# A change to a kernel

A Trainium2 kernel in raw Bass. Each change is traced through the code before it is run; then its result is given, and at the end why.

## The inputs

From the reference program:

~~~python
kernel_name = 'mk_macaron_d2_jaxref_r8_925d19'
~~~

The reference program's inputs, by name, type and shape:

~~~text
L0_attn_X: float32 [2, 1024, 128]
L0_attn_W_KQV: float32 [384, 128]
L0_attn_W_O: float32 [128, 128]
L0_ffn_weight_q: int8 [128, 128]
L0_ffn_weight_scale: float32 [128]
L0_ffn_bias: float32 [128]
L1_attn_w_q: float32 [16, 64, 128]
L1_attn_w_k: float32 [16, 64, 128]
L1_attn_w_v: float32 [16, 64, 128]
L1_attn_w_o: float32 [1024, 128]
L1_ffn_w_gate: int32 [384, 128]
L1_ffn_w_up: int32 [384, 128]
L1_ffn_w_down: int32 [128, 384]
~~~

## The kernel

This version passes the check below. Parts that the changes do not touch are left out, as marked.

~~~python
from contextlib import ExitStack
import concourse.bass as bass
from concourse import mybir
ALU = mybir.AluOpType
ACT = mybir.ActivationFunctionType
AX = mybir.AxisListType
F32 = mybir.dt.float32
BF16 = mybir.dt.bfloat16
F16 = mybir.dt.float16
I32 = mybir.dt.int32
I64 = mybir.dt.int64
P = 128
B = 2
S = 1024
T = S // P
H = 16
D0 = P // H
D1 = 64
HID = 384
HC = HID // P
SLOTS = 8
GH = 4
G = B * H // GH
GB = H // GH
SHIFT_TOP, SHIFT_LOW = 2.0**14, 2.0**3
QK_BOUND = 4096.0
NP = H // 2
LN_EPS = 1e-5
Q_EPS = 1e-6
MAGIC = 1.5 * 2.0**23
SCALE0 = float(D0) ** -0.5
SCALE1 = float(D1) ** -0.5
W_SCALE = 1.0 / 127.0
RING = 3
Q_PARTS = (0, 0, 1, 1, 0, 2)
K_PARTS = (0, 1, 0, 1, 2, 0)
SHIFT_SLOT = 6
def plan_units():
    units = []
    def int_ffn(s):
        for b in range(B):
            units.append((("turn", s, b), "A"))
            units.append((("mm", s, b), "V"))
    def gated_ffn(s):
        for b in range(B):
            units.append((("turn", s, b), "A"))
            for c in range(HC):
                units.append((("up", s, b, c), "AV"))
            units.append((("mm", s, b), "V"))
# ... lines 50 to 65 left out
UNITS = plan_units()
UNIT_AT = {key: n for n, (key, _) in enumerate(UNITS)}
def filled(key):
    return UNIT_AT[key] + 1
def read_by(engine, n):
    return sum(engine in who for _, who in UNITS[: n + 1])
def grouped(widths, heads):
    steps = []
    for t, w in widths:
        n = min(heads, 1 if w > 512 else 2 if w > 256 else 4)
        steps += [(t, j, n) for j in range(0, heads, n)]
    return steps
MAX_WIDTHS = [(t, (t + 1) * P) for t in range(T)]
EXP_WIDTHS = [(t, (T - t) * P) for t in range(T)]
MAX_STEPS, EXP_STEPS = grouped(MAX_WIDTHS, GH), grouped(EXP_WIDTHS, GH)
PAIR_MAXES, PAIR_EXPS = grouped(MAX_WIDTHS, 2), grouped(EXP_WIDTHS, 2)
KT_AT = (4, 10)
AHEAD = 2
def group_steps(exps, maxes, turn_after):
    steps = []
    due = list(MAX_STEPS) if maxes else []
# ... lines 87 to 101 left out
PROJ_AT = {3: "proj_q", 5: "proj_k", 12: "proj_v"}
MAX_FROM, MAX_EACH = 6,2
def pair_steps(exps, maxes, project):
    steps = []
    due = [("max", 1, m, "V") for m in PAIR_MAXES] if maxes else []
# ... lines 107 to 123 left out
    def __init__(self, steps, times=1, after=None):
        self.steps, self.times = steps, times
        self.before = after
        self.n0 = after.n0 + after.times * len(after.steps) if after else 0
        self.c0 = {e: (after.c0[e] + after.times * after.reads(e)) if after else 0 for e in "AV"}
        assert times == 1 or len(steps) % RING == 0
    def reads(self, e, upto=None):
        return sum(s[-1] == e for s in self.steps[:upto])
    def filled(self, k, i):
        return self.n0 + k + 1 + i * len(self.steps)
    def read(self, e, k, i):
        return self.c0[e] + self.reads(e, k + 1) + i * self.reads(e)
    def bank(self, k):
        return 2 * ((self.n0 + k) % RING)
# ... lines 138 to 150 left out
SETS = 3
GROUP_FIRST = Turn(
# ... lines 153 to 156 left out
GROUP_LOOP = Turn(SETS * group_steps(True, True, True), (G - 2) // SETS, GROUP_FIRST)
GROUP_LAST = Turn(group_steps(True, True, False) + group_steps(True, False, False), 1, GROUP_LOOP)
PAIR_FIRST = Turn(
# ... lines 160 to 162 left out
def pair_turns():
    turns, after = [], PAIR_FIRST
    for b in range(B):
        loop = Turn(SETS * pair_steps(True, True, True), (NP - 2) // SETS, after)
        ends = b == B - 1
        last = Turn(pair_steps(True, True, not ends) + pair_steps(True, not ends, not ends)
                    + [("wo", 0, None, "V")], 1, loop)
        turns.append((loop, last))
        after = last
    return turns
PAIR_TURNS = pair_turns()
def macaron_block_kernel(nc, x, w_kqv, w_o0, w_int, w_scale, bias, w_q, w_k, w_v, w_o1, w_gate, w_up,
                         w_down, ident, mask_q, mask_k, head_mask, rope_cos, rope_sin, out):
    ctx = ExitStack()
    with ctx:
        def sb(name, shape, dt=F32):
            return ctx.enter_context(nc.sbuf_tensor(name, shape, dt))
        def sem(name):
            return ctx.enter_context(nc.semaphore(name))
        X = sb("X", [P, B, T, P])
        work = sb("work", [P, 2, B, T, P])
        D = work[:, 0]
        W = work[:, 1]
        XQ = sb("XQ", [P, B, T, P], BF16)
        XQT = sb("XQT", [P, B, S], BF16)
        XT = sb("XT", [P, B, S])
        ffn_h = sb("ffn_h", [P, HC, S])
        big = sb("big", [P, 16384])
        Pr = sb("Pr", [P, 2, GH, S])
# ... lines 192 to 194 left out
        OT = sb("OT", [P, S])
# ... lines 196 to 210 left out
        bias_s = sb("bias_s", [P, P])
# ... lines 212 to 228 left out
        KT = [kt_01[:, 0], kt_01[:, 1], kt_2]
        QT = ffn_h[:, 0].bitcast(BF16).rearrange("p (n s) -> p n s", n=2)
# ... lines 231 to 233 left out
        VS = [vs_01[:, 0], vs_01[:, 1], XQ[:, :, :, :].rearrange("p b t c -> p (b t c)").bitcast(F32).rearrange(
# ... lines 235 to 239 left out
        YT = big[:, 8192:16384].rearrange("p (n s) -> p n s", n=NP)
# ... lines 241 to 244 left out
        V1 = [ffn_h[:, r].rearrange("p (t c) -> p t c", t=T) for r in range(SETS)]
# ... lines 246 to 252 left out
        R = prf[:, 4096:5120].rearrange("p (t c) -> p t c", t=4)
# ... lines 254 to 258 left out
        ps = ctx.enter_context(nc.psum_tensor("ps", [P, 8, 512], F32))
        def banks(b, n):
            return ps[:, b:b + n, :].rearrange("p a c -> p (a c)")
        def ubank(key):
            return 4 * (UNIT_AT[key] % 2)
# ... lines 264 to 267 left out
        norm_ready = sem("norm_ready")
        pe_unit, act_unit, dve_unit = sem("pe_unit"), sem("act_unit"), sem("dve_unit")
        split_done, dups_done, slots_set = sem("split_done"), sem("dups_done"), sem("slots_set")
        ring_filled, ring_act, ring_dve = sem("ring_filled"), sem("ring_act"), sem("ring_dve")
        ring_read = {"A": ring_act, "V": ring_dve}
        shift_ready, acts_laid = sem("shift_ready"), sem("acts_laid")
        v_staged, vs_set = sem("v_staged"), sem("vs_set")
        pv0, acc0_saved = sem("pv0"), sem("acc0_saved")
        pv1, acc1_saved = sem("pv1"), sem("acc1_saved")
        rows_set, w_staged = sem("rows_set"), sem("w_staged")
        bias_added = sem("bias_added")
        wmax_ready, scale_ready, w_scaled = sem("wmax_ready"), sem("scale_ready"), sem("w_scaled")
        high_done, low_done, copy_done = sem("high_done"), sem("low_done"), sem("copy_done")
        shift1_ready = sem("shift1_ready")
        summed = sem("summed")
        y_done = sem("y_done")
        dve_step = sem("dve_step")
# ... lines 285 to 290 left out
        def _(sp):
            for b in range(B):
                sp.dma_start(X[:, b], x_v[:, b]).then_inc(x_in[b], 16)
            sp.dma_start(wkqv_s[:], w_kqv).then_inc(w_in, 16)
            sp.dma_start(cosT, rope_cos).then_inc(w_in, 16)
            sp.dma_start(sinT, rope_sin).then_inc(w_in, 16)
            sp.dma_start(raw_gu[:, 0, :], w_gate).then_inc(w_in, 16)
            sp.dma_start(raw_gu[:, 1, :], w_up).then_inc(w_in, 16)
            sp.dma_start(raw_d, w_down.rearrange("(n p) c -> p n c", p=P)).then_inc(w_in, 16)
            sp.dma_start(wo0_s[:], w_o0).then_inc(w_in, 16)
            for n, w in enumerate((w_q, w_k, w_v)):
                sp.dma_start(wqkv1[:, n, :], w).then_inc(w_in, 16)
            sp.dma_start(wo1_s[:], w_o1.rearrange("(n p) c -> p n c", p=P)).then_inc(w_in, 16)
            for b in range(B):
                sp.wait_ge(dve_unit, read_by("V", UNIT_AT[("mm", 5, b)]))
                sp.dma_start(o_v[:, b], X[:, b]).then_inc(out_done, 16)
            sp.wait_ge(out_done, 16 * B)
        K_LOADS, W_LOADS = 7, 11
        FREE = 2
        START = 1
        @block.gpsimd
        def _(pool):
            g = nc.gpsimd
            def add_bias(s):
                for b in range(B):
                    pool.wait_ge(norm_ready, B * s + b + 1)
                    g.tensor_tensor(X[:, b], X[:, b], bias_s[:].unsqueeze(1).to_broadcast([P, T, P]),
                                    ALU.add).then_inc(bias_added, 1)
            g.memset(Qs[:, :, :, 6:8, :].rearrange("p n t s c -> p (n t) (s c)"), 0.0)
            g.memset(Ks[:, :, :, 6:8, :].rearrange("p n t s c -> p (n t) (s c)"), 0.0).then_inc(slots_set, 1)
            g.memset(vs_01[:], 0.0).then_inc(vs_set, 1)
            pool.wait_ge(slots_set, 1)
            g.memset(Ks[:, :, :, SHIFT_SLOT, :].rearrange("p n t (h d) -> p (n t) h d", h=2)[:, :, :, 0:3],
                     1.0).then_inc(slots_set, 1)
            add_bias(0)
            pool.wait_ge(pe_unit, filled(("turn", 0, B - 1)))
            g.memset(VS[2], 0.0).then_inc(vs_set, 1)
            pool.wait_ge(vs_set, 2)
            for r in range(SETS):
                g.memset(VS[r][:, :, :, D0:D0 + 1].rearrange("p t h c -> p (t h) c"), 1.0).then_inc(vs_set, 1)
            pool.wait_ge(vs_set, 2 + SETS)
            pool.wait_ge(act_unit, read_by("A", UNIT_AT[("qkv", B - 1, 1)]))
            for group in range(G):
                if group >= SETS:
                    pool.wait_ge(pv0, T * (group - SETS + 1) + FREE)
                g.tensor_copy(VS[group % SETS][:, :, :, 0:D0],
                              V0[:, group].rearrange("p t (h d) -> p t h d", h=GH)).then_inc(v_staged, 1)
            pool.wait_ge(ring_filled, GROUP_LAST.filled(len(GROUP_LAST.steps) - 1, 0))
            add_bias(2)
            pool.wait_ge(bias_added, 2 * B)
            for r in range(SETS):
                if r == SETS - 1:
                    pool.wait_ge(pe_unit, filled(("turn", 4, B - 1)))
                g.memset(Q2[r][D1:P], 0.0)
                g.memset(K2[r][D1:P], 0.0).then_inc(rows_set, 1)
                pool.wait_ge(rows_set, 3 * r + 1)
                g.memset(K2[r][D1:D1 + 2], SHIFT_LOW).then_inc(rows_set, 1)
                pool.wait_ge(rows_set, 3 * r + 2)
                g.memset(K2[r][D1:D1 + 1], SHIFT_TOP).then_inc(rows_set, 1)
                pool.wait_ge(rows_set, 3 * r + 3)
            def stage_weights(n, r):
                g.tensor_copy(ws1[:, r], wqkv1[:, 0:2, bass.ds(n * P, P)]).then_inc(w_staged, 1)
            def low_parts(first, start):
                r, pair = first % SETS, first + start
                for n, (low, high) in enumerate(((Q2[r][0:D1], Q1[r]), (K1[r][D1:P], K1[r]))):
                    pool.wait_ge(high_done, 2 * pair + n + 1)
                    for head in range(2):
                        rows = slice(head * D1, (head + 1) * D1)
                        if n or head or first:
                            pool.wait_ge(low_done, 4 * pair + 2 * n + head)
                        if n and head:
                            pool.wait_ge(copy_done, 2 * pair + 2)
                        g.tensor_tensor(low[:, head], qk_raw[rows, n], high[rows, head],
                                        ALU.subtract).then_inc(low_done, 1)
            def pair_turn(turn, i, first, start):
                done = 0
                for k, (kind, h, arg, reader) in enumerate(turn.steps):
                    pair = first + start + done
                    if kind == "exp":
                        t, j, n = arg
                        if (t, j) == (0, 0) and first + done + 2 < B * NP:
                            pool.wait_ge(low_done, 4 * (pair + 2))
                            stage_weights((first + done + 2) % NP + start, (first + done + 2) % SETS)
                            pool.wait_ge(w_staged, pair + 3)
                        elif (t, j) == (0, 0):
                            pool.wait_ge(low_done, 4 * B * NP)
                        if t and j + n == 2:
                            pool.wait_ge(ring_act, turn.read("A", k, i))
                            pool.wait_ge(summed, (T - 1) * pair + t - 1 + START)
                            total = Psum[(first + done) % SETS][:, :, t * P:]
                            g.tensor_tensor(total, total, Pr1[(t - 1) % 3][:, :, 0:(T - t) * P], ALU.add).then_inc(summed, 1)
                    if turn is PAIR_FIRST and kind == "proj_v":
                        low_parts(first + h, 0)
                    if kind == "sums" and first + done + 2 < B * NP:
                        pool.wait_ge(summed, (T - 1) * (pair + 1) + START)
                        low_parts(first + done + 2, start)
                    if kind == "sums":
                        done += 1
            pool.wait_ge(w_scaled, 1)
            pool.wait_ge(rows_set, 3 * SETS)
            stage_weights(0, 0)
            stage_weights(1, 1)
            pool.wait_ge(w_staged, 2)
            pair_turn(PAIR_FIRST, 0, -1, 0)
            for b, (loop, last) in enumerate(PAIR_TURNS):
# ... lines 396 to 399 left out
        def _(act):
            a = nc.scalar
            for dst, src in ((id_s[:], ident), (raw_int, w_int), (wsc_s[:], w_scale), (bias_s[:], bias),
                             (raw_masks[:, 0], mask_q), (raw_masks[:, 1], mask_k), (hm_s[:], head_mask)):
                act.dma_start(dst, src).then_inc(k_in, 16)
            def unit(key):
                act.wait_ge(pe_unit, filled(key))
            def ln_square(s, b):
                act.wait_ge(centred, B * s + b + 1)
                a.activation(W[:, b], D[:, b], ACT.Square).then_inc(squared, 1)
            def ln_root(s, b):
                act.wait_ge(var_ready, B * s + b + 1)
                a.activation(stats[:, 3, b, :], stats[:, 2, b, :], ACT.Sqrt).then_inc(sd_ready, 1)
            def turned(s, b, dst, bf=False):
                key = ("turn", s, b)
                unit(key)
                src = banks(ubank(key), 1).bitcast(BF16) if bf else banks(ubank(key), 2)
                a.activation(dst, src, ACT.Copy).then_inc(act_unit, 1)
            def norm(s):
                for b in range(B):
                    ln_square(s, b)
                for b in range(B):
                    ln_root(s, b)
            def gated(s):
                norm(s)
                for b in range(B):
                    turned(s, b, XT[:, b])
                    for c in range(HC):
                        key = ("up", s, b, c)
                        unit(key)
                        last = ("up", s, b, c - 2) if c >= 2 else ("up", s, b - 1, c + 1) if b else None
                        if last:
                            act.wait_ge(dve_unit, read_by("V", UNIT_AT[last]))
                        a.activation(ffn_g[:, c % 2 if b == 0 else (c + 1) % 2], banks(ubank(key), 2),
                                     ACT.Silu).then_inc(act_unit, 1)
# ... lines 435 to 440 left out
            def copy_values(b, half):
                key = ("qkv", b, half)
                unit(key)
                src = ps[:, ubank(key):ubank(key) + 4, 2 * P:3 * P]
                a.activation(V0[:, b * GB:(b + 1) * GB, 4 * half:4 * half + 4, :].rearrange("p g t c -> p t g c"),
                             src.rearrange("p t (g c) -> p t g c", g=GB), ACT.Copy).then_inc(act_unit, 1)
            def copy_parts(b, half):
                act.wait_ge(split_done, 2 * b + half + 1)
                for stack, parts in ((Qs, Q_PARTS), (Ks, K_PARTS)):
                    for slot, part in enumerate(parts):
                        if slot != parts.index(part):
                            view = stack[:, b * NP:(b + 1) * NP, 4 * half:4 * half + 4]
                            ins = a.activation(view[:, :, :, slot, :], view[:, :, :, parts.index(part), :],
                                               ACT.Copy)
                ins.then_inc(dups_done, 1)
# ... lines 456 to 461 left out
            def group_turn(turn, i, g0):
                base, par = g0
                done = 0
                for k, (kind, ahead, arg, reader) in enumerate(turn.steps):
                    if kind == "heads":
                        done += 1
                        continue
                    if reader != "A":
                        continue
                    slot = banks(turn.bank(k), 2)
                    r = (par + done + ahead) % SETS
                    if kind == "k":
                        act.wait_ge(ring_filled, turn.filled(k, i))
                        for hh in range(2):
                            ins = a.activation(KT[r][:, 2 * arg + hh], slot.bitcast(BF16)[:, 0:S], ACT.Copy,
                                               scale=hm_s[:, hh:hh + 1])
                        ins.then_inc(ring_act, 1)
                    if kind == "exp":
                        t, j, n = arg
                        w = (T - t) * P
                        if j == 0:
                            act.wait_ge(pv0, T * (base + done) + t + 1)
                        act.wait_ge(ring_filled, turn.filled(k, i))
                        src = slot.rearrange("p (n c) -> p n c", n=n)[:, :, 0:w]
                        a.activation(Pr[:, t % 2, j:j + n, 0:w], src, ACT.Exp, scale=SCALE0).then_inc(ring_act, 1)
                        if t == T - 1:
                            act.wait_ge(pv0, T * (base + done + 1) + FREE)
                            a.activation(OT[:], banks(6, 2), ACT.Copy).then_inc(acc0_saved, 1)
# ... lines 490 to 512 left out
            def pair_turn(turn, i, first, start):
                done = 0
                for k, (kind, h, arg, reader) in enumerate(turn.steps):
                    slot = banks(turn.bank(k), 2)
                    if kind in ("proj_q", "proj_k"):
                        n, pair = int(kind == "proj_k"), first + start + done + h
                        if first + done + h > 0:
                            act.wait_ge(low_done, 4 * pair - 2 + 2 * n)
                        act.wait_ge(ring_filled, turn.filled(k, i))
                        a.activation(qk_raw[:, n], slot, ACT.Copy).then_inc(ring_act, 1)
                    if kind == "proj_v":
                        act.wait_ge(ring_filled, turn.filled(k, i))
                        a.activation(V1[(first + done + h) % SETS], slot.rearrange("p (t c) -> p t c", t=T),
                                     ACT.Copy).then_inc(ring_act, 1)
                    if kind == "shift":
                        act.wait_ge(ring_filled, turn.filled(k, i))
                        a.activation(Q2[(first + done + 1) % SETS][D1:D1 + 2, h],
                                     slot.bitcast(F16)[D1:D1 + 2, 0:S], ACT.Copy).then_inc(ring_act, 1)
                    if kind == "exp":
                        t, j, n = arg
                        w, pair = (T - t) * P, first + start + done
                        if j == 0 and (t == 1 or t > 3):
                            behind = max(t - 3, 0)
                            act.wait_ge(pv1, T * pair + behind + (t > 1) + START)
                            act.wait_ge(summed, (T - 1) * pair + behind + START)
                        act.wait_ge(ring_filled, turn.filled(k, i))
                        dst = Pr1[(t - 1) % 3] if t else Psum[(first + done) % SETS]
                        a.activation(dst[:, j:j + n, 0:w], slot.rearrange("p (n c) -> p n c", n=n)[:, :, 0:w],
                                     ACT.Exp, scale=exp_scale[:, 0:1]).then_inc(ring_act, 1)
                        if t == T - 1:
                            act.wait_ge(pv1, T * (pair + 1) + START)
                            act.wait_ge(y_done, pair + START)
                            a.activation(y_raw[:], banks(6, 2), ACT.Copy).then_inc(acc1_saved, 1)
                    if kind == "sums":
                        act.wait_ge(ring_filled, turn.filled(k, i))
                        a.activation(sums_s, slot, ACT.Copy).then_inc(ring_act, 1)
                        done += 1
# ... lines 550 to 556 left out
        def _(dve):
            v = nc.vector
            steps = [0, None, 0]
            def link(ins):
                ins.then_inc(dve_step, 1)
                steps[0] += 1
                dve.wait_ge(dve_step, steps[0] if steps[1] is None else steps[0] + steps[1] * steps[2])
            def small(ap):
                return ap.unsqueeze(2).to_broadcast([P, T, P])
# ... lines 566 to 569 left out
            def centre(s, b):
                if s == 0:
                    dve.wait_ge(x_in[b], 16)
                link(v.reduce_sum(stats[:, 0, b, :], X[:, b], AX.X))
                link(v.tensor_scalar(stats[:, 1, b, :], stats[:, 0, b, :], 1.0 / P, None, ALU.mult))
                v.tensor_tensor(D[:, b], X[:, b], small(stats[:, 1, b, :]), ALU.subtract).then_inc(centred, 1)
            def variance(s, b):
                dve.wait_ge(squared, B * s + b + 1)
                link(v.reduce_sum(stats[:, 0, b, :], W[:, b], AX.X))
                v.tensor_scalar(stats[:, 2, b, :], stats[:, 0, b, :], 1.0 / P, LN_EPS, ALU.mult,
                                ALU.add).then_inc(var_ready, 1)
            def normalise(s, b):
                dve.wait_ge(sd_ready, B * s + b + 1)
                r, t, var = stats[:, 4, b, :], stats[:, 5, b, :], stats[:, 2, b, :]
                link(v.reciprocal(r, stats[:, 3, b, :]))
                link(v.tensor_tensor(t, r, r, ALU.mult))
                link(v.tensor_tensor(t, t, var, ALU.mult))
                link(v.tensor_scalar(t, t, -0.5, 1.5, ALU.mult, ALU.add))
                link(v.tensor_tensor(r, r, t, ALU.mult))
                return v.tensor_tensor(D[:, b], D[:, b], small(r), ALU.mult)
            def norm(s, to_turn=True):
                for b in range(B):
                    centre(s, b)
                for b in range(B):
                    variance(s, b)
                for b in range(B):
                    ins = normalise(s, b)
                    if to_turn:
                        ins.then_inc(norm_ready, 1)
                    else:
                        link(ins)
            def prepare():
                dve.wait_ge(k_in, 16 * K_LOADS)
                v.tensor_copy(idb_s[:], id_s[:])
                v.tensor_copy(idh_s[:], id_s[:])
                v.tensor_copy(mq_s[:], raw_masks[:, 0])
                v.tensor_copy(mk_s[:], raw_masks[:, 1])
                v.tensor_copy(wint_s[:], raw_int.bitcast(I32).rearrange("p (c two) -> p c two", two=2)[:, :, 0]).then_inc(wprep, 1)
                v.tensor_scalar(wsc_s[:], wsc_s[:], 0.5, None, ALU.mult)
                link(v.tensor_scalar(bias_s[:], bias_s[:], 0.5, None, ALU.mult))
            def int_ffn(s):
# ... lines 611 to 613 left out
                for b in range(B):
# ... lines 615 to 619 left out
                    link(v.tensor_scalar(W[:, b], W[:, b], MAGIC, MAGIC, ALU.add, ALU.subtract))
                    v.tensor_scalar(XQ[:, b], W[:, b], 127.0, -128.0, ALU.min, ALU.max).then_inc(norm_ready, 1)
                for b in range(B):
                    key = ("mm", s, b)
                    dve.wait_ge(pe_unit, filled(key))
                    acc = banks(ubank(key), 2).rearrange("p (t c) -> p t c", t=T)
                    for t in range(T):
                        ins = v.scalar_tensor_tensor(W[:, b, t], acc[:, t], stats[:, 7, b, t:t + 1], wsc_s[:],
                                                     ALU.mult, ALU.mult)
                    ins.then_inc(dve_unit, 1)
                    dve.wait_ge(dve_unit, read_by("V", UNIT_AT[key]))
                    dve.wait_ge(bias_added, B * (s // 2) + b + 1)
                    link(v.tensor_tensor(X[:, b], X[:, b], W[:, b], ALU.add))
            def add_to_x(key, b, factor):
                dve.wait_ge(pe_unit, filled(key))
                acc = banks(ubank(key), 2).rearrange("p (t c) -> p t c", t=T)
                v.scalar_tensor_tensor(X[:, b], acc, factor, X[:, b], ALU.mult, ALU.add).then_inc(dve_unit, 1)
                dve.wait_ge(dve_unit, read_by("V", UNIT_AT[key]))
            def gated(s):
                norm(s)
                for b in range(B):
                    for c in range(HC):
                        key = ("up", s, b, c)
                        dve.wait_ge(act_unit, read_by("A", UNIT_AT[key]))
                        dve.wait_ge(pe_unit, filled(key))
                        v.tensor_tensor(ffn_h[:, c], ffn_g[:, c % 2 if b == 0 else (c + 1) % 2],
                                        banks(ubank(key) + 2, 2), ALU.mult).then_inc(dve_unit, 1)
                    add_to_x(("mm", s, b), b, 0.5)
# ... lines 648 to 681 left out
            v.tensor_reduce(wmax[:, 1:2], wqkv1[:, 1], AX.X, ALU.max,
                            apply_absolute_value=True).then_inc(wmax_ready, 1)
            def group_turn(turn, i, base, next_group, par=0):
                done = 0
                for k, (kind, ahead, arg, reader) in enumerate(turn.steps):
                    if reader != "V":
                        continue
                    dve.wait_ge(ring_filled, turn.filled(k, i))
                    slot = banks(turn.bank(k), 2)
                    if kind == "max":
                        t, j, n = arg
                        src = slot.rearrange("p (n c) -> p n c", n=n)[:, :, 0:(t + 1) * P]
                        v.tensor_reduce(mx0[:, t, j:j + n], src, AX.X, ALU.max, negate=True).then_inc(ring_dve, 1)
                        if (t, j + n) == (T - 1, GH):
                            dve.wait_ge(ring_dve, turn.read("V", k, i))
                            view = Qs[:, bass.ds(2 * (next_group + done), 2), :, SHIFT_SLOT, :]
                            view = view.rearrange("p a t (h d) -> p a t h d", h=2)
                            by_pair = [m.rearrange("p t (a h) -> p a t h", a=2) for m in (mx0[:], mr0[:, 0], mr0[:, 1])]
                            link(v.tensor_copy(view[:, :, :, :, 0], by_pair[0]))
                            link(v.tensor_tensor(by_pair[1], by_pair[0], view[:, :, :, :, 0], ALU.subtract))
                            link(v.tensor_copy(view[:, :, :, :, 1], by_pair[1]))
                            link(v.tensor_tensor(by_pair[2], by_pair[1], view[:, :, :, :, 1], ALU.subtract))
                            v.tensor_copy(view[:, :, :, :, 2], by_pair[2]).then_inc(shift_ready, 1)
                    if kind in ("q", "shifted_q"):
                        dst = QT if kind == "q" else QmT[(par + done + ahead) % SETS]
                        v.tensor_copy(dst, slot.bitcast(BF16).rearrange("p (n s) -> p n s", n=2)).then_inc(ring_dve, 1)
                    if kind == "heads":
                        src = slot.rearrange("p (t h c) -> p t h c", t=T, h=GH)
                        link(v.reciprocal(rs0[:], src[:, :, :, D0]))
                        v.tensor_tensor(acts[:, base + done].rearrange("p t (h d) -> p t h d", h=GH),
                                        src[:, :, :, 0:D0], rs0[:].unsqueeze(3).to_broadcast([P, T, GH, D0]),
                                        ALU.mult).then_inc(ring_dve, 1)
                        done += 1
            def looped(times, links, body):
                start = steps[0]
                with dve.Fori(0, times) as i:
                    steps[1:] = [i, links]
                    body(i)
                assert steps[0] == start + links, (steps[0] - start, links)
                steps[:] = [start + links * times, None, 0]
# ... lines 722 to 726 left out
            dve.wait_ge(pe_unit, filled(("wscale",)))
            v.tensor_scalar(wsum[:], ps[:, ubank(("wscale",)), 0:2], 1e-15, None, ALU.max).then_inc(dve_unit, 1)
            dve.wait_ge(dve_unit, read_by("V", UNIT_AT[("wscale",)]))
            link(v.reciprocal(wsum[:], wsum[:]))
# ... lines 731 to 740 left out
            def pair_turn(turn, i, first, start):
                done = 0
                for k, (kind, h, arg, reader) in enumerate(turn.steps):
                    slot = banks(turn.bank(k), 2)
                    if kind in ("proj_q", "proj_k"):
                        n = 2 * (first + start + done + h) + (2 if kind == "proj_k" else 1)
                        r = (first + done + h) % SETS
                        dve.wait_ge(ring_act, turn.read("A", k, i))
                        stack, raw = (Q1[r], qk_raw[:, 0]) if kind == "proj_q" else (K1[r], qk_raw[:, 1])
                        v.tensor_copy(stack[0:D1, 0], raw[0:D1])
                        v.tensor_copy(stack[D1:P, 1], raw[D1:P]).then_inc(high_done, 1)
                        dve.wait_ge(high_done, n)
                        if kind == "proj_q":
                            v.tensor_copy(stack[D1:P, 0], stack[0:D1, 0])
                        else:
                            v.tensor_copy(K2[r][0:D1, 0], stack[0:D1, 0])
                            v.tensor_copy(K2[r][0:D1, 1], stack[D1:P, 1])
                        v.tensor_copy(stack[0:D1, 1], stack[D1:P, 1]).then_inc(copy_done, 1)
                    if kind == "max":
                        t, j, n = arg
                        dve.wait_ge(ring_filled, turn.filled(k, i))
                        src = slot.rearrange("p (n c) -> p n c", n=n)[:, :, 0:(t + 1) * P]
                        v.tensor_reduce(mx1[:, j:j + n, t], src, AX.X, ALU.max, negate=True).then_inc(ring_dve, 1)
                        if (t, j + n) == (T - 1, 2):
                            dve.wait_ge(ring_dve, turn.read("V", k, i))
                            link(v.tensor_scalar(mx1[:], mx1[:], 1 / SHIFT_TOP, None, ALU.mult))
                            link(v.tensor_copy(sh1[:, :, :, 0], mx1[:]))
                            link(v.tensor_tensor(mx1[:], mx1[:], sh1[:, :, :, 0], ALU.subtract))
                            v.tensor_scalar(sh1[:, :, :, 1], mx1[:], SHIFT_TOP / SHIFT_LOW, None,
                                            ALU.mult).then_inc(shift1_ready, 1)
                    if kind == "sums":
                        dve.wait_ge(ring_act, turn.read("A", k, i))
                        link(v.reciprocal(rec_s, sums_s))
                        v.tensor_tensor(YT[:, bass.ds((first + done) % NP + start, 1)].rearrange("p n s -> p (n s)"),
                                        y_raw[:], rec_s, ALU.mult).then_inc(y_done, 1)
                        done += 1
                    if kind == "wo":
                        dve.wait_ge(ring_filled, turn.filled(k, i))
                        half = X[:, first // NP]
                        v.tensor_tensor(half, slot.rearrange("p (t c) -> p t c", t=T), half,
                                        ALU.add).then_inc(ring_dve, 1)
            pair_turn(PAIR_FIRST, 0, -1, 0)
            for b, (loop, last) in enumerate(PAIR_TURNS):
                looped(loop.times, 4 * SETS, lambda i: pair_turn(loop, i, b * NP, SETS * i))
                pair_turn(last, 0, (b + 1) * NP - 2, 0)
            dve.wait_ge(ring_dve, last.read("V", len(last.steps) - 1, 0))
            gated(5)
        @block.tensor
        def _(pe):
            te = nc.tensor
            def unit(key, ring=None):
                n = UNIT_AT[key]
                if n >= 2:
                    for e, s in (("A", act_unit), ("V", dve_unit)):
                        if e in UNITS[n - 2][1]:
                            pe.wait_ge(s, read_by(e, n - 2))
                if ring:
                    for e in "AV":
                        pe.wait_ge(ring_read[e], ring.read(e, len(ring.steps) - 1, 0))
                return ubank(key)
            def turn_half(key, src, ident_ap, bf=False, ring=None):
                b0 = unit(key, ring)
                for t in range(T):
                    if bf:
                        dst = banks(b0, 1).bitcast(BF16)[:, t * P:(t + 1) * P]
                    else:
                        dst = banks(b0, 2)[:, t * P:(t + 1) * P]
                    ins = te.transpose(dst, src(t), ident_ap)
                ins.then_inc(pe_unit, 1)
            def int_ffn(s):
                for b in range(B):
                    pe.wait_ge(norm_ready, B * s + b + 1)
                    turn_half(("turn", s, b), lambda t: XQ[:, b, t], idb_s[:], True)
                    key = ("mm", s, b)
                    b0 = unit(key)
                    pe.wait_ge(act_unit, read_by("A", UNIT_AT[("turn", s, b)]))
                    for t in range(T):
                        ins = te.matmul(banks(b0, 2)[:, t * P:(t + 1) * P], XQT[:, b, t * P:(t + 1) * P],
                                        wint_s[:], start=True, stop=True)
                    ins.then_inc(pe_unit, 1)
            def gated(s):
                for b in range(B):
                    pe.wait_ge(norm_ready, B * s + b + 1)
                    turn_half(("turn", s, b), lambda t: D[:, b, t], id_s[:])
                    for c in range(HC):
# ... lines 826 to 845 left out
            for b in range(B):
                pe.wait_ge(norm_ready, B * 1 + b + 1)
                turn_half(("turn", 1, b), lambda t: D[:, b, t], id_s[:])
            for b in range(B):
# ... lines 850 to 858 left out
            def free_slot(turn, k, i):
                for e, count in turn.freed(k, i):
                    pe.wait_ge(ring_read[e], count)
                return banks(turn.bank(k), 2)
            def scores(slot, off, lhsT, rhs, w, mask, mask_at):
                for c in range(0, w, 512):
                    n = min(512, w - c)
                    diag = c <= mask_at < c + n
                    ins = te.matmul(slot[:, off + c:off + c + n], lhsT, rhs[:, c:c + n], start=True, stop=not diag)
                    if diag:
                        ins = te.matmul(slot[:, off + mask_at:off + mask_at + P], idb_s[:], mask[:],
                                        start=False, stop=True)
                return ins
            def group_turn(turn, i, base, par):
                done = 0
                waiting = None
                def weigh(t, read):
                    gcount = base + done
                    pe.wait_ge(ring_act, read)
                    if t == 0:
                        pe.wait_ge(acc0_saved, gcount)
                        pe.wait_ge(v_staged, gcount + 1)
                    q0 = t * P
                    for bank in range(2):
                        a0, a1 = max(q0, 512 * bank), 512 * (bank + 1)
                        if a0 >= a1:
                            continue
                        for j in range(GH):
                            ins = te.matmul(ps[32 * j:32 * j + 32, 6 + bank, a0 - 512 * bank:512],
                                            VS[(par + done) % SETS][:, t, j], Pr[:, t % 2, j, a0 - q0:a1 - q0],
                                            start=t == 0, stop=t == 4 * bank + 3, tile_position=(0, 32 * j))
                    ins.then_inc(pv0, 1)
                for k, (kind, ahead, arg, reader) in enumerate(turn.steps):
                    g = base + done + ahead
                    r = (par + done + ahead) % SETS
                    if kind == "exp" and arg[:2] == (0, 0):
                        last = [q for q in range(k) if turn.steps[q][0] == "shifted_q"]
                        if last:
                            pe.wait_ge(ring_dve, turn.read("V", last[-1], i))
                        else:
                            pe.wait_ge(ring_dve, turn.c0["V"] + i * turn.reads("V"))
                    if kind == "max" and arg[:2] == (0, 0):
                        last = [q for q in range(k) if turn.steps[q][0] == "q"]
                        for e in "AV":
                            if last:
                                pe.wait_ge(ring_read[e], turn.read(e, last[-1], i))
                            else:
                                pe.wait_ge(ring_read[e], turn.c0[e] + i * turn.reads(e))
                    if kind == "heads":
                        pe.wait_ge(acc0_saved, base + done + 1)
                    if kind == "shifted_q":
                        pe.wait_ge(shift_ready, g + 1)
# ... lines 911 to 928 left out
                                rows = src[:, bass.ds(2 * g + pair, 1), t].rearrange("p n s c -> p (n s c)")
                                ins = te.transpose(dst[:, c:c + P], rows, idb_s[:])
                    if kind == "heads":
                        for t in range(T):
                            ins = te.transpose(slot[:, t * P:(t + 1) * P], OT[:, t * P:(t + 1) * P], id_s[:])
                    ins.then_inc(ring_filled, 1)
                    nxt = turn.steps[k + 1][0] if k + 1 < len(turn.steps) else None
                    if waiting and (kind in ("exp", "shifted_q") or nxt == "heads"):
                        weigh(*waiting)
                        waiting = None
                    if kind == "exp" and arg[1] + arg[2] == GH:
                        waiting = (arg[0], turn.read("A", k, i))
                        if nxt == "heads":
                            weigh(*waiting)
                            waiting = None
                    if kind == "heads":
                        done += 1
            for n in range(2):
                u = UNIT_AT[("qkv", B - 1, 1)] - n
                pe.wait_ge(act_unit, read_by("A", u))
                pe.wait_ge(dve_unit, read_by("V", u))
# ... lines 950 to 966 left out
            pe.wait_ge(wmax_ready, 1)
            te.matmul(ps[:, b0, 0:2], ones_s[:], wmax[:], start=True, stop=True).then_inc(pe_unit, 1)
            int_ffn(2)
            pe.wait_ge(wprep, 2)
            gated(3)
            for b in range(B):
                pe.wait_ge(norm_ready, B * 4 + b + 1)
                turn_half(("turn", 4, b), lambda t: D[:, b, t], id_s[:])
            def pair_turn(turn, i, first, start):
                done = 0
                waiting = None
                def weigh(t, read, r, pair):
                    pe.wait_ge(ring_act, read)
                    if t == 0:
                        pe.wait_ge(acc1_saved, pair + START)
                    q0 = t * P
                    src = Pr1[(t - 1) % 3] if t else Psum[r]
                    for bank in range(2):
                        a0, a1 = max(q0, 512 * bank), 512 * (bank + 1)
                        if a0 >= a1:
                            continue
                        for h in range(2):
                            ins = te.matmul(ps[h * D1:(h + 1) * D1, 6 + bank, a0 - 512 * bank:512],
                                            V1[r][:, t, h * D1:(h + 1) * D1], src[:, h, a0 - q0:a1 - q0],
                                            start=t == 0, stop=t == 4 * bank + 3, tile_position=(0, h * D1))
                    ins.then_inc(pv1, 1)
                def read_before(e, k, kinds):
                    last = [q for q in range(k) if turn.steps[q][0] in kinds]
                    if last:
                        pe.wait_ge(ring_read[e], turn.read(e, last[-1], i))
                    else:
                        pe.wait_ge(ring_read[e], turn.c0[e] + i * turn.reads(e))
# ... lines 999 to 1017 left out
                for k, (kind, h, arg, reader) in enumerate(turn.steps):
                    here = (first + done) % SETS
                    whole = first + start + done
                    if kind == "max" and arg[:2] == (0, 0):
                        pe.wait_ge(low_done, 4 * (whole + 1) + 4)
                        pe.wait_ge(copy_done, 2 * (whole + 1) + 2)
                    if kind == "shift":
                        pe.wait_ge(shift1_ready, whole + 2)
                    if kind == "exp" and arg[:2] == (0, 0):
                        read_before("A", k, ("shift",))
                    if kind == "proj_q":
                        pe.wait_ge(w_staged, whole + h + 1)
                    if kind == "sums":
                        pe.wait_ge(summed, (T - 1) * (whole + 1) + START)
                    if kind == "wo":
                        pe.wait_ge(y_done, whole + START)
                    slot = free_slot(turn, k, i)
                    if kind in ("max", "exp"):
# ... lines 1036 to 1058 left out
                    if kind == "wo":
                        for t in range(T):
                            for n in range(NP):
                                ins = te.matmul(slot[:, t * P:(t + 1) * P], YT[:, n, t * P:(t + 1) * P],
                                                wo1_s[:, n], start=n == 0, stop=n == NP - 1)
                    ins.then_inc(ring_filled, 1)
                    after = turn.steps[k + 1][0] if k + 1 < len(turn.steps) else None
                    if waiting and (kind == "exp" or waiting[0] == T - 1):
                        weigh(*waiting)
                        waiting = None
                    if kind == "exp" and arg[1] + arg[2] == 2:
                        waiting = (arg[0], turn.read("A", k, i), here, whole)
                        if after == "sums":
                            weigh(*waiting)
                            waiting = None
                    if kind == "sums":
                        done += 1
            for n in range(2):
                pe.wait_ge(act_unit, read_by("A", UNIT_AT[("turn", 4, B - 1)] - n))
            pair_turn(PAIR_FIRST, 0, -1, 0)
            pe.wait_ge(rows_set, 3 * SETS)
# ... lines 1080 to 1084 left out
def _constants():
# ... lines 1086 to 1090 left out
    cos = np.tile(np.repeat(np.cos(ang), 2, axis=1), (1, 2 * H))
    sin = np.repeat(np.sin(ang), 2, axis=1)
    sin[:, 0::2] *= -1
    sin = np.tile(sin, (1, 2 * H))
# ... lines 1095 to 1104 left out
def kernel(L0_attn_X, L0_attn_W_KQV, L0_attn_W_O, L0_ffn_weight_q, L0_ffn_weight_scale, L0_ffn_bias,
# ... lines 1106 to 1109 left out
    def lay(a):
        return np.ascontiguousarray(a)
# ... lines 1112 to 1128 left out
    args = [nc.dram_tensor(f"in_{n}_dram", a.shape, mybir.dt.from_np(a.dtype), kind="ExternalInput").ap()
            for n, a in arrays.items()]
    args.append(nc.dram_tensor("out_0_dram", (B * S, P), F32, kind="ExternalOutput").ap())
# ... lines 1132 to 1135 left out
~~~

## The check

Each version is built for the chip and then run in the instruction-level simulator with its race detector on. The run must end, and the outputs must be finite and agree with the reference within bounds. A version can fail by a data race, a semaphore race, a deadlock, NaN or inf, wrong values, a read of memory that it has not written, or a refusal by the build. The simulator fills memory that was never written with NaN and refuses most reads of bytes that still belong to an earlier tile.

## Change 1, to the kernel above

~~~diff
--- before.py
+++ after.py
@@ -275,7 +275,6 @@
         pv0, acc0_saved = sem("pv0"), sem("acc0_saved")
         pv1, acc1_saved = sem("pv1"), sem("acc1_saved")
         rows_set, w_staged = sem("rows_set"), sem("w_staged")
-        bias_added = sem("bias_added")
         wmax_ready, scale_ready, w_scaled = sem("wmax_ready"), sem("scale_ready"), sem("w_scaled")
         high_done, low_done, copy_done = sem("high_done"), sem("low_done"), sem("copy_done")
         shift1_ready = sem("shift1_ready")
@@ -311,18 +310,12 @@
         @block.gpsimd
         def _(pool):
             g = nc.gpsimd
-            def add_bias(s):
-                for b in range(B):
-                    pool.wait_ge(norm_ready, B * s + b + 1)
-                    g.tensor_tensor(X[:, b], X[:, b], bias_s[:].unsqueeze(1).to_broadcast([P, T, P]),
-                                    ALU.add).then_inc(bias_added, 1)
             g.memset(Qs[:, :, :, 6:8, :].rearrange("p n t s c -> p (n t) (s c)"), 0.0)
             g.memset(Ks[:, :, :, 6:8, :].rearrange("p n t s c -> p (n t) (s c)"), 0.0).then_inc(slots_set, 1)
             g.memset(vs_01[:], 0.0).then_inc(vs_set, 1)
             pool.wait_ge(slots_set, 1)
             g.memset(Ks[:, :, :, SHIFT_SLOT, :].rearrange("p n t (h d) -> p (n t) h d", h=2)[:, :, :, 0:3],
                      1.0).then_inc(slots_set, 1)
-            add_bias(0)
             pool.wait_ge(pe_unit, filled(("turn", 0, B - 1)))
             g.memset(VS[2], 0.0).then_inc(vs_set, 1)
             pool.wait_ge(vs_set, 2)
@@ -336,8 +329,6 @@
                 g.tensor_copy(VS[group % SETS][:, :, :, 0:D0],
                               V0[:, group].rearrange("p t (h d) -> p t h d", h=GH)).then_inc(v_staged, 1)
             pool.wait_ge(ring_filled, GROUP_LAST.filled(len(GROUP_LAST.steps) - 1, 0))
-            add_bias(2)
-            pool.wait_ge(bias_added, 2 * B)
             for r in range(SETS):
                 if r == SETS - 1:
                     pool.wait_ge(pe_unit, filled(("turn", 4, B - 1)))
@@ -377,6 +368,8 @@
                         if t and j + n == 2:
                             pool.wait_ge(ring_act, turn.read("A", k, i))
                             pool.wait_ge(summed, (T - 1) * pair + t - 1 + START)
+                            if t == 1:
+                                pool.wait_ge(pv1, T * pair + 1 + START)
                             total = Psum[(first + done) % SETS][:, :, t * P:]
                             g.tensor_tensor(total, total, Pr1[(t - 1) % 3][:, :, 0:(T - t) * P], ALU.add).then_inc(summed, 1)
                     if turn is PAIR_FIRST and kind == "proj_v":
@@ -628,7 +621,7 @@
                                                      ALU.mult, ALU.mult)
                     ins.then_inc(dve_unit, 1)
                     dve.wait_ge(dve_unit, read_by("V", UNIT_AT[key]))
-                    dve.wait_ge(bias_added, B * (s // 2) + b + 1)
+                    link(v.tensor_tensor(W[:, b], W[:, b], bias_s[:].unsqueeze(1).to_broadcast([P, T, P]), ALU.add))
                     link(v.tensor_tensor(X[:, b], X[:, b], W[:, b], ALU.add))
             def add_to_x(key, b, factor):
                 dve.wait_ge(pe_unit, filled(key))
@@ -871,23 +864,20 @@
                 return ins
             def group_turn(turn, i, base, par):
                 done = 0
-                waiting = None
-                def weigh(t, read):
-                    gcount = base + done
+                due = []
+                def weigh(t, read, bank):
                     pe.wait_ge(ring_act, read)
-                    if t == 0:
+                    if (t, bank) == (0, 0):
+                        gcount = base + done
                         pe.wait_ge(acc0_saved, gcount)
                         pe.wait_ge(v_staged, gcount + 1)
-                    q0 = t * P
-                    for bank in range(2):
-                        a0, a1 = max(q0, 512 * bank), 512 * (bank + 1)
-                        if a0 >= a1:
-                            continue
-                        for j in range(GH):
-                            ins = te.matmul(ps[32 * j:32 * j + 32, 6 + bank, a0 - 512 * bank:512],
-                                            VS[(par + done) % SETS][:, t, j], Pr[:, t % 2, j, a0 - q0:a1 - q0],
-                                            start=t == 0, stop=t == 4 * bank + 3, tile_position=(0, 32 * j))
-                    ins.then_inc(pv0, 1)
+                    a0, a1 = max(t * P, 512 * bank), 512 * (bank + 1)
+                    for j in range(GH):
+                        ins = te.matmul(ps[32 * j:32 * j + 32, 6 + bank, a0 - 512 * bank:512],
+                                        VS[(par + done) % SETS][:, t, j], Pr[:, t % 2, j, a0 - t * P:a1 - t * P],
+                                        start=t == 0, stop=t == 4 * bank + 3, tile_position=(0, 32 * j))
+                    if bank == 1:
+                        ins.then_inc(pv0, 1)
                 for k, (kind, ahead, arg, reader) in enumerate(turn.steps):
                     g = base + done + ahead
                     r = (par + done + ahead) % SETS
@@ -932,15 +922,14 @@
                         for t in range(T):
                             ins = te.transpose(slot[:, t * P:(t + 1) * P], OT[:, t * P:(t + 1) * P], id_s[:])
                     ins.then_inc(ring_filled, 1)
-                    nxt = turn.steps[k + 1][0] if k + 1 < len(turn.steps) else None
-                    if waiting and (kind in ("exp", "shifted_q") or nxt == "heads"):
-                        weigh(*waiting)
-                        waiting = None
+                    nxt = turn.steps[k + 1] if k + 1 < len(turn.steps) else (None,)
+                    if due and kind in ("exp", "max", "k"):
+                        weigh(*due.pop(0))
                     if kind == "exp" and arg[1] + arg[2] == GH:
-                        waiting = (arg[0], turn.read("A", k, i))
-                        if nxt == "heads":
-                            weigh(*waiting)
-                            waiting = None
+                        due += [(arg[0], turn.read("A", k, i), bank) for bank in range(arg[0] // 4, 2)]
+                    while due and (kind == "shifted_q" or nxt[0] == "heads"
+                                   or nxt[0] == "exp" and due[0][0] <= nxt[2][0] - 2):
+                        weigh(*due.pop(0))
                     if kind == "heads":
                         done += 1
             for n in range(2):
@@ -974,22 +963,20 @@
                 turn_half(("turn", 4, b), lambda t: D[:, b, t], id_s[:])
             def pair_turn(turn, i, first, start):
                 done = 0
-                waiting = None
-                def weigh(t, read, r, pair):
+                due = []
+                def weigh(t, bank, read, r, pair):
                     pe.wait_ge(ring_act, read)
-                    if t == 0:
+                    if (t, bank) == (0, 0):
                         pe.wait_ge(acc1_saved, pair + START)
                     q0 = t * P
                     src = Pr1[(t - 1) % 3] if t else Psum[r]
-                    for bank in range(2):
-                        a0, a1 = max(q0, 512 * bank), 512 * (bank + 1)
-                        if a0 >= a1:
-                            continue
-                        for h in range(2):
-                            ins = te.matmul(ps[h * D1:(h + 1) * D1, 6 + bank, a0 - 512 * bank:512],
-                                            V1[r][:, t, h * D1:(h + 1) * D1], src[:, h, a0 - q0:a1 - q0],
-                                            start=t == 0, stop=t == 4 * bank + 3, tile_position=(0, h * D1))
-                    ins.then_inc(pv1, 1)
+                    a0, a1 = max(q0, 512 * bank), 512 * (bank + 1)
+                    for h in range(2):
+                        ins = te.matmul(ps[h * D1:(h + 1) * D1, 6 + bank, a0 - 512 * bank:512],
+                                        V1[r][:, t, h * D1:(h + 1) * D1], src[:, h, a0 - q0:a1 - q0],
+                                        start=t == 0, stop=t == 4 * bank + 3, tile_position=(0, h * D1))
+                    if bank == 1:
+                        ins.then_inc(pv1, 1)
                 def read_before(e, k, kinds):
                     last = [q for q in range(k) if turn.steps[q][0] in kinds]
                     if last:
@@ -1062,15 +1049,14 @@
                                 ins = te.matmul(slot[:, t * P:(t + 1) * P], YT[:, n, t * P:(t + 1) * P],
                                                 wo1_s[:, n], start=n == 0, stop=n == NP - 1)
                     ins.then_inc(ring_filled, 1)
-                    after = turn.steps[k + 1][0] if k + 1 < len(turn.steps) else None
-                    if waiting and (kind == "exp" or waiting[0] == T - 1):
-                        weigh(*waiting)
-                        waiting = None
+                    nxt = turn.steps[k + 1] if k + 1 < len(turn.steps) else (None,)
+                    if due:
+                        weigh(*due.pop(0))
                     if kind == "exp" and arg[1] + arg[2] == 2:
-                        waiting = (arg[0], turn.read("A", k, i), here, whole)
-                        if after == "sums":
-                            weigh(*waiting)
-                            waiting = None
+                        due += [(arg[0], bank, turn.read("A", k, i), here, whole) for bank in range(arg[0] // 4, 2)]
+                    while due and (nxt[0] in ("shift", "sums")
+                                   or nxt[0] == "exp" and due[0][0] <= nxt[2][0] - 3):
+                        weigh(*due.pop(0))
                     if kind == "sums":
                         done += 1
             for n in range(2):
~~~

### Trace

1. The hunks, in order.
 - `bias_added` is dropped as a semaphore.
 - Pool loses `add_bias(0)`, `add_bias(2)`, their `norm_ready` waits and `pool.wait_ge(bias_added, 2 * B)`.
 - Pool's `pair_turn` gains a wait on `pv1` at t == 1, before the add into `Psum`.
 - DVE's `int_ffn` adds `bias_s` into `W[:, b]` in place of the `bias_added` wait.
 - PE's `group_turn` splits `weigh` by PSUM bank (6, 7) and queues the pieces in `due`; `pv0` is incremented only after bank 1.
 - PE's `pair_turn` does the same with `pv1`.

2. The bias on DVE. `W[:, b]` is written by eight `scalar_tensor_tensor` instructions; the last increments `dve_unit`, and `dve.wait_ge(dve_unit, ...)` follows. The Trainium skill's VectorE page says a same-engine read after write needs a semaphore. The wait supplies it for the first add, and `link` supplies it between the two adds. Both operands are fp32 in SBUF over 128 partitions, so start quadrants match. `bias_s` was halved under `link` in `prepare`; its loads are covered by `k_in`. The value changes only from (X+bias)+W to X+(W+bias). `int_ffn` is not inside `looped`, so the two links need no count in the `assert steps[0] == start + links`. X now has one compute writer here instead of two.

3. What else did Pool's removed waits order? At the start, `add_bias(0)` stood before `pool.wait_ge(pe_unit, filled(("turn", 0, B - 1)))`. That wait is still there, and PE reaches that unit only after `norm_ready` 2, so the `VS[2]` memset over XQ stays after PE's last read of it.

4. Later, `norm_ready` 5 and 6 stood between the end of group attention and the memsets of `Q2[0]`, `K2[0]`, `Q2[1]`, `K2[1]`. Do these now run too early? The wait that remains is `ring_filled` at the last step of GROUP_LAST. PE completes matmuls in order, so every group score, stack transpose and weighing is finished there, and `acc0_saved` was met before the last heads transposes, so ACT's last exp is finished too. DVE's last `heads` division and the first output projection may still run. The declarations giving the storage of Q2 and K2 are left out, so an overlap with those late buffers can neither be shown nor excluded. The third set keeps its own `turn 4` wait. No printed line shows a conflict; this stays a residual risk.

5. Group counts. `range(arg[0] // 4, 2)` gives banks 0, 1 for t = 0..3 and bank 1 for t = 4..7, the same pieces as the old `a0 >= a1` test left. At t = 0 the columns are 0:512 and 512:1024; at t = 3, 384:512 and 512:1024; at t = 7, 896:1024. Bank 1 is last for each t, so `pv0` still rises by 8 per group, and in-order PE completion makes the increment cover bank 0 also.

6. Is Pr, with two slots, reused safely, and can ACT's wait be met? Exp t waits for `T * (base + done) + t + 1`. The added 2 of FREE makes this weighings through t-2. Before the first fill of exp t, PE flushes while `due[0][0] <= nxt[2][0] - 2`. For t = 2, the pieces (0,0) and (0,1) are gone; for t = 7, everything through 5 is gone. Thus ACT never waits on a weighing behind a blocked fill. Each weighing waits on its own exp, already filled, whose own precondition was flushed earlier: no cycle.

7. The tail: after exp 7 ACT waits for all eight. At most pieces 6 and 7 are still due; `nxt[0] == "heads"` flushes them before the heads fill, which itself waits on `acc0_saved`. Max, k and exp steps drain one each, and `shifted_q` drains all. `done` changes only after heads, so `VS[(par + done) % SETS]` and `gcount` name the right group. The old code likewise emitted the final weighing before heads, and the queue ends empty there.

8. PSUM accumulation. `start=t == 0` occurs once per bank and per 32-partition quadrant j, so the `first_mm` region of the PSUM page does not cross j. Score matmuls between the pieces use ring banks 0 to 5 through `bank(k)`. ACT reads banks 6, 7 after `pv0` is complete, and the next (0, 0) waits for `acc0_saved`; bank 1 follows in order.

9. Pair attention, the first trip. Exp 0 writes `Psum[r]`; weighing 0 reads all of it; Pool then adds into columns 128 onward. Formerly, weighing 0 was issued before the fill of exp (1, 1), so Pool's wait on that exp's ACT read implied it. Now (0,0) pops after the fill of (1,0), but (0,1) can pop after the fill of (1,1). Does Pool overwrite what bank 1 still reads? The new `pool.wait_ge(pv1, T * pair + 1 + START)` needs one weighing of this pair, posted after (0, 1). For pair 0 that is 2, for pair 5 it is 42. The hazard is closed.

10. Pr1 has three slots. Exp 4 waits for `T*pair + 1 + 1 + START`, weighings 0 and 1, plus the first sum. PE flushes t <= 1 before filling exp 4, and Pool's first add needs only exp 1 and weighing 0. Exp 7 needs weighings through 4, which are flushed first. Exp 1 needs all weighings of the preceding pair, flushed before its `sums`. No circular wait appears.

11. The remaining waits: PE's `sums` waits for seven adds per pair; Pool's seventh needs exp 7, whose conditions are issued. After exp 7 only pieces 6 and 7 can remain; each following step pops one, and `shift` or `sums` as next step drains all. `V1[r]` is rewritten for a later pair only after ACT passed the older pair's final `pv1` wait. In `due`, the tuple order (t, bank, read, r, pair) matches `weigh`'s parameters, and `nxt = (None,)` never reaches `nxt[2]`.

12. Weighing these: the riskiest new access is Pool's update of `Psum` beside the delayed bank 1 weighing, and the added `pv1` wait closes it. The earlier Q2 and K2 memsets rest on storage that is left out, though `ring_filled` still guards them after all group PE work. Both queues drain before any consumer that waits on them. The forecast is a pass.

Verdict before the run: it passes the check (chance of passing: 83 in 100).

### Result

The version passed the check.

## Why change 1 passed

A near version failed with a data race:

~~~text
RaceCondition: Single-core race (core 0)
WRITE(Pr) without proper synchronization with prior op READ(Pr) which is PE instruction #2448, but this WRITE is only synchronized with PE instructions through #2447.
Prior Instruction I-7648 :  PE Matmult wait:S[ring_act]>=R[PE_tmp_7629] out=[dt.float32@ps_set+3584:[[4096, 64], [1, 512]]] in=[dt.float32@Pr_set+512:[[8192, 128], [1, 512]], dt.float32@ffn_h_set:[[3072, 128], [1, 64]]] start_tensor_calc=True stop_tensor_calc=False tile_size=(128, 64) tile_position=(0, 0) 
[cut]
~~~

From that version to this one (the hunks that bear on the fault; 5 others are left out):

~~~diff
--- before.py
+++ after.py
@@ -378,4 +369,6 @@
                             pool.wait_ge(ring_act, turn.read("A", k, i))
                             pool.wait_ge(summed, (T - 1) * pair + t - 1 + START)
+                            if t == 1:
+                                pool.wait_ge(pv1, T * pair + 1 + START)
                             total = Psum[(first + done) % SETS][:, :, t * P:]
                             g.tensor_tensor(total, total, Pr1[(t - 1) % 3][:, :, 0:(T - t) * P], ALU.add).then_inc(summed, 1)
~~~

The easiest place to break is Pool's add into `Psum`. In pair attention the split `weigh` pops one piece per step, so with no steps between, (0, 1) is issued after the fill of exp (1, 1). Formerly the whole of weighing 0 preceded that fill, and Pool's `ring_act` wait on its exp implied it, because matmuls complete in program order (Trainium skill, TensorE page).

The near version lacks `pool.wait_ge(pv1, T * pair + 1 + START)`. Its message shows the read at `ps_set+3584`, which is 7 × 512, bank 7, with `start_tensor_calc=True` (t = 0), 64 output partitions, and source `Pr_set+512`: the bank 1 piece of weighing 0, first head. The WRITE is ordered only through #2447, one short of #2448. The message cuts off the writer; it is likely Pool's add into `Psum`, whose storage lines are left out but which the read places in `Pr`.

The rule, from the message and the code: an overwrite of what another engine reads needs a wait that covers the last read. `pv1` rises after bank 1 only, so the added wait covers both pieces. It is met: PE drains t = 0 at the latest before exp 3, while ACT first needs this pair's add at exp 4. The removal of `bias_added` is harmless: DVE now adds the bias itself, under `link`.

The trace in hindsight. The forecast was right, and by the real cause: step 9 decided it, finding the delayed (0, 1) piece and the `pv1` wait, values 2 and 42 for pairs 0 and 5. One step is false. Step 10: "Pool's first add needs only exp 1 and weighing 0"; it also waits for `summed` at 7 × pair + 1, the earlier adds. The conclusion stands, since those adds come first on Pool's own queue. Step 4's doubt on Q2 and K2 rested on left-out storage lines; the pass settles it in the simulator for this program. Steps 7 and 11 lean on the left-out `group_steps` and `pair_steps` for step order. A chip run: not run.

To carry over. When a matmul pass is split and partly issued later, check each overwriter of its source buffer: a wait on a neighbouring fill or exp may have implied the read was finished, and then an explicit wait that covers the last piece is needed.
